# Rebalancing the three-stage batch pipeline: first-layer weight steps moved ahead, multiply steps split differently between the vector and pool engines, and bank fills reordered across tensor, scalar and vector streams

A Trainium2 kernel in raw Bass, reviewed for correctness before it was run.

## The reference

~~~python
import numpy as np
import jax
import jax.numpy as jnp
def _softmax(x, axis=-1):
    return jax.nn.softmax(x, axis=axis)
def _gelu(x):
    return jax.nn.gelu(x, approximate=True)
def _silu(x):
    return jax.nn.silu(x)
def _sigmoid(x):
    return jax.nn.sigmoid(x)
def _layernorm(x, axis=-1, eps=1e-05):
    m = jnp.mean(x, axis=axis, keepdims=True)
    v = jnp.var(x, axis=axis, keepdims=True)
    return (x - m) / jnp.sqrt(v + eps)
def _scatter_add(tgt, idx, src, axis=0):
    return tgt.at[idx].add(src)
def _segment_sum(src, seg, n):
    return jax.ops.segment_sum(src, seg, n)
kernel_name = 'mk_adj_seq_d2_adj_r2_c8966f'
def setup_inputs(seed: int=0):
    np.random.seed(seed)
    _w = jnp.asarray
    def _rec_inputs():
        import jax
        import jax.numpy as jnp
        _gk = jax.random.key(seed)
        x = -0.0005207 + 1.001 * jax.random.normal(jax.random.fold_in(_gk, 1), (16, 512, 256), jnp.float32)
        _w = (1.0 + jnp.arange(512, dtype=jnp.float32)) ** (-0.5)
        _w = _w / _w.mean()
        _pij = jnp.clip(0.00390625 * _w[:, None] * _w[None, :], 0.0, 1.0)
        _a = jax.random.uniform(jax.random.fold_in(_gk, 2), (16, 512, 512)) < _pij
        _a = jnp.logical_or(_a, jnp.swapaxes(_a, -1, -2))
        _a = jnp.logical_or(_a, jnp.eye(512, dtype=bool))
        _af = _a.astype(jnp.float32)
        _af = _af * jax.random.uniform(jax.random.fold_in(_gk, 3), (16, 512, 512), jnp.float32, 0.05, 5.22011)
        adj = _af
        return (x, adj)
    x, adj = _rec_inputs()
    def _L0_gnn_setup():
        import jax, jax.numpy as jnp
        import numpy as np
        EPS = 1e-06
        ALPHA = 0.2
        def layer_norm(x, g, b):
            mu = jnp.mean(x, axis=-1, keepdims=True)
            var = jnp.mean(jnp.square(x - mu), axis=-1, keepdims=True)
            return (x - mu) * jax.lax.rsqrt(var + EPS) * g + b
        def graph_attention(x, bias, W, a_src, a_dst):
            B, N, D = x.shape
            H, Dh = a_src.shape
            h = jnp.einsum('bnd,dhk->bhnk', x, W.reshape(D, H, Dh))
            s = jnp.einsum('bhnk,hk->bhn', h, a_src)
            t = jnp.einsum('bhnk,hk->bhn', h, a_dst)
            e = jax.nn.leaky_relu(s[:, :, :, None] + t[:, :, None, :], ALPHA)
            e = e + bias[:, None, :, :]
            attn = jax.nn.softmax(e, axis=-1)
            out = jnp.einsum('bhij,bhjk->bhik', attn, h)
            return out.transpose(0, 2, 1, 3).reshape(B, N, H * Dh)
        key = jax.random.key(seed)
        ks = jax.random.split(key, 8)
        B, N, D, H = (2, 1024, 256, 8)
        Dh = D // H
        sc = 1.0 / np.sqrt(D)
        return {'x': jax.random.normal(ks[0], (B, N, D), jnp.float32), 'bias': jax.random.normal(ks[1], (B, N, N), jnp.float32), 'W1': jax.random.normal(ks[2], (D, D), jnp.float32) * sc, 'a_src1': jax.random.normal(ks[3], (H, Dh), jnp.float32) * sc, 'a_dst1': jax.random.normal(ks[4], (H, Dh), jnp.float32) * sc, 'g1': jnp.ones((D,), jnp.float32), 'b1': jnp.zeros((D,), jnp.float32), 'W2': jax.random.normal(ks[5], (D, D), jnp.float32) * sc, 'a_src2': jax.random.normal(ks[6], (1, D), jnp.float32) * sc, 'a_dst2': jax.random.normal(ks[7], (1, D), jnp.float32) * sc, 'g2': jnp.ones((D,), jnp.float32), 'b2': jnp.zeros((D,), jnp.float32)}
    _L0_gnn_all = _L0_gnn_setup()
    _L0_gnn_in = {k: v for k, v in _L0_gnn_all.items() if k in ('W1', 'a_src1', 'a_dst1', 'g1', 'b1', 'W2', 'a_src2', 'a_dst2', 'g2', 'b2')}
    del _L0_gnn_all
    def _L1_gnn_setup():
        import jax, jax.numpy as jnp
        import numpy as np
        NUM_HEADS = 8
        EPS = 1e-09
        key = jax.random.key(seed)
        ks = jax.random.split(key, 8)
        B, N, D = (2, 1024, 256)
        s = 1.0 / np.sqrt(D)
        x = jax.random.normal(ks[0], (B, N, D), dtype=jnp.float32)
        adjacency = jax.random.uniform(ks[1], (B, N, N), dtype=jnp.float32)
        W_q = jax.random.normal(ks[2], (D, D), dtype=jnp.float32) * s
        W_k = jax.random.normal(ks[3], (D, D), dtype=jnp.float32) * s
        W_v = jax.random.normal(ks[4], (D, D), dtype=jnp.float32) * s
        b_q = jnp.zeros((D,), jnp.float32)
        b_k = jnp.zeros((D,), jnp.float32)
        b_v = jnp.zeros((D,), jnp.float32)
        w_g = jax.random.normal(ks[5], (2 * D,), dtype=jnp.float32) * (1.0 / np.sqrt(2 * D))
        b_g = jnp.zeros((), jnp.float32)
        return {'x': x, 'adjacency': adjacency, 'W_q': W_q, 'b_q': b_q, 'W_k': W_k, 'b_k': b_k, 'W_v': W_v, 'b_v': b_v, 'w_g': w_g, 'b_g': b_g}
    _L1_gnn_all = _L1_gnn_setup()
    _L1_gnn_in = {k: v for k, v in _L1_gnn_all.items() if k in ('W_q', 'b_q', 'W_k', 'b_k', 'W_v', 'b_v', 'w_g', 'b_g')}
    del _L1_gnn_all
    return {'x': x, 'adj': adj, 'L0_gnn_W1': _L0_gnn_in['W1'], 'L0_gnn_a_src1': _L0_gnn_in['a_src1'], 'L0_gnn_a_dst1': _L0_gnn_in['a_dst1'], 'L0_gnn_g1': _L0_gnn_in['g1'], 'L0_gnn_b1': _L0_gnn_in['b1'], 'L0_gnn_W2': _L0_gnn_in['W2'], 'L0_gnn_a_src2': _L0_gnn_in['a_src2'], 'L0_gnn_a_dst2': _L0_gnn_in['a_dst2'], 'L0_gnn_g2': _L0_gnn_in['g2'], 'L0_gnn_b2': _L0_gnn_in['b2'], 'L1_gnn_W_q': _L1_gnn_in['W_q'], 'L1_gnn_b_q': _L1_gnn_in['b_q'], 'L1_gnn_W_k': _L1_gnn_in['W_k'], 'L1_gnn_b_k': _L1_gnn_in['b_k'], 'L1_gnn_W_v': _L1_gnn_in['W_v'], 'L1_gnn_b_v': _L1_gnn_in['b_v'], 'L1_gnn_w_g': _L1_gnn_in['w_g'], 'L1_gnn_b_g': _L1_gnn_in['b_g']}
def reference(x, adj, L0_gnn_W1, L0_gnn_a_src1, L0_gnn_a_dst1, L0_gnn_g1, L0_gnn_b1, L0_gnn_W2, L0_gnn_a_src2, L0_gnn_a_dst2, L0_gnn_g2, L0_gnn_b2, L1_gnn_W_q, L1_gnn_b_q, L1_gnn_W_k, L1_gnn_b_k, L1_gnn_W_v, L1_gnn_b_v, L1_gnn_w_g, L1_gnn_b_g):
    import jax
    import jax.numpy as jnp
    def _L0_gnn_ref(x, bias, W1, a_src1, a_dst1, g1, b1, W2, a_src2, a_dst2, g2, b2):
        import jax, jax.numpy as jnp
        import numpy as np
        EPS = 1e-06
        ALPHA = 0.2
        def layer_norm(x, g, b):
            mu = jnp.mean(x, axis=-1, keepdims=True)
            var = jnp.mean(jnp.square(x - mu), axis=-1, keepdims=True)
            return (x - mu) * jax.lax.rsqrt(var + EPS) * g + b
        def graph_attention(x, bias, W, a_src, a_dst):
            B, N, D = x.shape
            H, Dh = a_src.shape
            h = jnp.einsum('bnd,dhk->bhnk', x, W.reshape(D, H, Dh))
            s = jnp.einsum('bhnk,hk->bhn', h, a_src)
            t = jnp.einsum('bhnk,hk->bhn', h, a_dst)
            e = jax.nn.leaky_relu(s[:, :, :, None] + t[:, :, None, :], ALPHA)
            e = e + bias[:, None, :, :]
            attn = jax.nn.softmax(e, axis=-1)
            out = jnp.einsum('bhij,bhjk->bhik', attn, h)
            return out.transpose(0, 2, 1, 3).reshape(B, N, H * Dh)
        attn_in = layer_norm(x, g1, b1)
        attn = graph_attention(attn_in, bias, W1, a_src1, a_dst1) + x
        attn_in2 = layer_norm(attn, g2, b2)
        out = graph_attention(attn_in2, bias, W2, a_src2, a_dst2) + attn
        return out
    def _L1_gnn_ref(x, adjacency, W_q, b_q, W_k, b_k, W_v, b_v, w_g, b_g):
        import jax, jax.numpy as jnp
        import numpy as np
        NUM_HEADS = 8
        EPS = 1e-09
        B, N, D = x.shape
        H = NUM_HEADS
        hd = D // H
        Q = (x @ W_q + b_q).reshape(B, N, H, hd)
        K = (x @ W_k + b_k).reshape(B, N, H, hd)
        V = (x @ W_v + b_v).reshape(B, N, H, hd)
        scores = jnp.einsum('bihd,bjhd->bhij', Q, K) / jnp.sqrt(jnp.float32(hd))
        a = x @ w_g[:D]
        c = x @ w_g[D:]
        soul_bias = a[:, :, None] + c[:, None, :] + b_g
        scores = scores + (soul_bias + jnp.log(adjacency + EPS))[:, None, :, :]
        attn = jax.nn.softmax(scores, axis=-1)
        out = jnp.einsum('bhij,bjhd->bihd', attn, V).reshape(B, N, D)
        return out + x
    x = _L0_gnn_ref(x, adj, L0_gnn_W1, L0_gnn_a_src1, L0_gnn_a_dst1, L0_gnn_g1, L0_gnn_b1, L0_gnn_W2, L0_gnn_a_src2, L0_gnn_a_dst2, L0_gnn_g2, L0_gnn_b2)
    x = _L1_gnn_ref(x, adj, L1_gnn_W_q, L1_gnn_b_q, L1_gnn_W_k, L1_gnn_b_k, L1_gnn_W_v, L1_gnn_b_v, L1_gnn_w_g, L1_gnn_b_g)
    return x
_drawn_inputs = setup_inputs
def setup_inputs(seed=0):
    import zlib
    import numpy as np
    out = dict(_drawn_inputs(seed))
    spreads = {'L0_gnn_g1': (1.0, 0.2),
     'L0_gnn_b1': (0.0, 0.1),
     'L0_gnn_g2': (1.0, 0.2),
     'L0_gnn_b2': (0.0, 0.1),
     'L1_gnn_b_q': (0.0, 0.296),
     'L1_gnn_b_k': (0.0, 0.8),
     'L1_gnn_b_v': (0.0, 0.1)}
    factors = {}
    for name, (base, spread) in spreads.items():
        noise = np.random.default_rng([zlib.crc32(name.encode()), seed]).standard_normal(out[name].shape)
        drawn = base * np.exp(spread * noise) if base else spread * noise
        out[name] = jnp.asarray(drawn.astype(out[name].dtype))
    for name, factor in factors.items():
        out[name] = (out[name] * factor).astype(out[name].dtype)
    return out
~~~

## The kernel before

This version passed the check below.

Parts that the change does not touch are left out, as marked.

~~~python
from contextlib import ExitStack
import concourse.bass as bass
from concourse import mybir
F32 = mybir.dt.float32
F32R = mybir.dt.float32r
ALU = mybir.AluOpType
ACT = mybir.ActivationFunctionType
AX_X = mybir.AxisListType.X
P = 128
START = 3
class Batch:
    def __init__(self, register, shift=0):
        self.register, self.shift = register, shift
    def count(self, per_batch, more=0):
        return self.register * per_batch + (self.shift * per_batch + more + START)
class Banks:
    def __init__(self, fills, size, filled, emptied):
        self.fills, self.size, self.filled, self.emptied = fills, size, filled, emptied
        self.number = {key: n for n, (key, _) in enumerate(fills)}
        self.by = {key: engine for key, engine in fills}
        self.total = {e: sum(engine == e for _, engine in fills) for e in emptied}
    def bank(self, key):
# ... lines 23 to 33 left out
        n = self.number[key] - self.size
        if n >= 0:
            self.wait_emptied(pe, b, self.fills[n][0])
        else:
            last = max(m for m in range(len(self.fills)) if m % self.size == self.bank(key))
            later = [engine for _, engine in self.fills[last:]]
            pe.wait_ge(self.emptied[later[0]], b.count(self.total[later[0]], 1 - later.count(later[0])))
def two_gat_layers_then_biased_attention(
    nc, x, adj, W1, a_src1, a_dst1, g1, b1, W2, a_src2, a_dst2, g2, b2,
    W_q, b_q, W_k, b_k, W_v, b_v, w_g, b_g, out,
):
    B, N, D = x.shape
    H, DH = a_src1.shape
    IT = N // P
    KT = D // P
    QUADS = H // 4
    HALF = DH // QUADS
    SCALE = float(DH) ** -0.5
    LN_EPS = 1e-6
    ADJ_EPS = 1e-9
    SLOPE = 0.2
    A_BUFS, B_BUFS = 2, 3
    assert DH == 32 and D == 256 and N == 512 and KT == QUADS == 2
    STEPS = [(q, jt) for q in range(QUADS) for jt in range(IT)]
    NS = len(STEPS)
    DVE_STEPS = [5, 7]
    POOL_STEPS = [n for n in range(NS) if n not in DVE_STEPS]
    A_PROBS = NS + 1
    with ExitStack() as ctx:
        def sb(name, shape, dt=F32):
            return ctx.enter_context(nc.sbuf_tensor(name, shape, dt))
        def ps(name, shape):
            return ctx.enter_context(nc.psum_tensor(name, shape, F32))
        ident = sb("ident", [P, P])
        select_head = sb("select_head", [P, H, P], F32R)
        ones = sb("ones", [P, QUADS, DH])
        minus_half = sb("minus_half", [P, IT])
        w1 = sb("w1", [P, KT, D])
        w2 = sb("w2", [P, KT, D])
        wq = sb("wq", [P, KT, D])
        wk = sb("wk", [P, KT, D])
        wv = sb("wv", [P, KT, D])
        wg = sb("wg", [P, KT, 64])
        wa1 = sb("wa1", [P, KT, 64])
        wa2 = sb("wa2", [P, KT, 64])
        gb = sb("gb", [P, 4, KT])
        qk_bias = sb("qk_bias", [P, 3, KT])
        bv = sb("bv", [P, D])
        bg = sb("bg", [64, 1])
        x_rows = sb("x_rows", [P, IT, D])
        adj_rows = sb("adj_rows", [P, IT, N])
        neg_adj_max = sb("neg_adj_max", [P, IT])
        exp_adj_t = sb("exp_adj_t", [P, IT, N])
        stats = sb("stats", [P, IT, 6])
# ... lines 88 to 141 left out
        def sem(name):
            return ctx.enter_context(nc.semaphore(name))
# ... lines 144 to 163 left out
        var_ready = counted("var_ready")
        rstd_ready = counted("rstd_ready")
        normed_ready = counted("normed_ready")
        t_max_ready = counted("t_max_ready")
        exp_rows_ready = counted("exp_rows_ready")
        g_split = counted("g_split")
        probs_a_ready = counted("probs_a_ready")
        probs_a_used = counted("probs_a_used")
        rows2_filled = counted("rows2_filled")
        rows2_emptied = counted("rows2_emptied")
        heads_a_emptied = counted("heads_a_emptied")
        x2_ready = counted("x2_ready")
        x3_ready = counted("x3_ready")
        parts_split = counted("parts_split")
        probs_b_vec = counted("probs_b_vec")
        probs_b_pool = counted("probs_b_pool")
        probs_b_used = counted("probs_b_used")
        heads_b_emptied = counted("heads_b_emptied")
        out_ready = counted("out_ready")
        stats_ready = counted("stats_ready")
        mean_ready = counted("mean_ready")
        target_max_found = counted("target_max_found")
        recip_2_ready = counted("recip_2_ready")
        front_fills = [(("feat", 0, m), "act") for m in range(KT)] + [(("st", 0), "act")] \
            + [(("exp_t", jt), "act") for jt in range(IT)] + [(("cols", 0), "act")] \
            + [(("h", 0, n), "vec") for n in range(2)] + [(("g", h), "act") for h in range(H)]
        A = Banks(
            [(("den",), "vec")] + [(("back", n), "vec") for n in range(2)]
            + [(("feat", 1, m), "act") for m in range(KT)] + [(("st", 1), "act")]
            + [(("h", 1, n), "vec") for n in range(2)] + [(("cols", 1), "act"), (("g2",), "act")]
            + front_fills + [(("adj_t", jt), "act") for jt in range(IT)],
            2, counted("a_filled"), {"act": counted("a_emptied_act"), "vec": counted("a_emptied_vec")})
        A0 = Banks(front_fills, 2, counted("first_filled"),
                   {"act": counted("first_emptied_act"), "vec": counted("first_emptied_vec")})
        def max_fills(heads):
            return [(("max", h, it), "vec") for h in heads for it in range(IT)]
        def score_fills(steps):
            return [(("score", n, g), "act") for n in steps for g in range(4)]
        MAX_AND_SCORES = max_fills(range(4)) + [(("max_t", 0), "act")] + max_fills((4,)) + score_fills((0,)) \
            + max_fills((5,)) + score_fills((1,)) + max_fills((6,)) + score_fills((2,)) + max_fills((7,)) \
            + [(("max_t", 1), "act")] + score_fills(range(3, NS))
        Bb = Banks(
            [(("feat", m), "act") for m in range(KT)] + [(("q", m), "act") for m in range(KT)]
            + [(("k", m), "act") for m in range(KT)] + [(("ac",), "act")] + [(("v", n), "vec") for n in range(2)]
            + MAX_AND_SCORES
            + [(("den",), "vec")] + [(("back", n), "vec") for n in range(2)],
            2, counted("b_filled"), {"act": counted("b_emptied_act"), "vec": counted("b_emptied_vec")})
        def bank_a(ring, key):
            return ring_a[:, ring.bank(key), :]
        def bank_b(key):
            return ring_b[:, Bb.bank(key), :]
# ... lines 215 to 232 left out
        N_WEIGHT_LOADS = len(weight_loads) + len(late_loads)
        CONSTS = 18
        STACK_DMAS = 4 * 6 + 4
        VEC_STEPS = 2 * (2 + 1) + IT
# ... lines 237 to 317 left out
        def _(pool):
# ... lines 319 to 338 left out
            def inverse_deviation(b, layer):
                pool.wait_ge(var_ready, b.count(2, layer + 1))
                pool.tensor_tensor(rstd[:, layer, :], var_eps[:, layer, :], minus_half[:],
                                   ALU.pow).then_inc(rstd_ready, 1)
            def multiply(b, n):
                Bb.wait_emptied(pool, b, ("score", n, 3))
                p = probs_b[:, n % B_BUFS, :, :]
# ... lines 346 to 352 left out
            def pair(n, a, b):
                inverse_deviation(a, 1)
                inverse_deviation(n, 0)
                for s in POOL_STEPS:
                    multiply(b, s)
            def last(b):
                for n in POOL_STEPS:
                    multiply(b, n)
            loop(pool, first, pair, last)
        @block.scalar
        def _(act):
# ... lines 364 to 374 left out
            def exp_adjacency(b, before):
                act.wait_ge(adj_max_ready, b.count(IT, IT))
                if before is not None:
                    act.wait_ge(probs_a_used, before.count(A_PROBS, NS))
                for it in range(IT):
                    nc.scalar.activation(exp_adj[:, it, :], adj_rows[:, it, :], ACT.Exp,
# ... lines 381 to 387 left out
            def factor_rows(ring, r, b, layer):
# ... lines 389 to 397 left out
                nc.scalar.activation(fc_rows[32:32 + heads, :], bank[32:32 + heads, :], ACT.Exp,
                                     bias=t_max[32:32 + heads, 2:3], scale=-(1.0 - SLOPE)).then_inc(ring.emptied["act"], 1)
            def factor_columns(ring, r, layer):
                ring.wait_filled(act, r, ("cols", layer))
                nc.scalar.activation(fc_cols[:, layer, :, :],
                                     bank_a(ring, ("cols", layer)).rearrange("p (t c) -> p t c", c=P)[:, :, 0:64],
                                     ACT.Copy).then_inc(ring.emptied["act"], 1)
            def g_everywhere(ring, r, h):
                ring.wait_filled(act, r, ("g", h))
                nc.scalar.activation(g_all[:, h, :], bank_a(ring, ("g", h)), ACT.Copy).then_inc(ring.emptied["act"], 1)
# ... lines 408 to 420 left out
            def adjacency_turned(b, multiplied):
                if multiplied is not None:
                    act.wait_ge(probs_b_vec, multiplied.count(len(DVE_STEPS), len(DVE_STEPS)))
                    act.wait_ge(probs_b_pool, multiplied.count(len(POOL_STEPS), len(POOL_STEPS)))
                for jt in range(IT):
# ... lines 426 to 453 left out
            def exp_scores(b, n):
                if n >= B_BUFS:
                    act.wait_ge(probs_b_used, b.count(NS, n - B_BUFS + 1))
                else:
                    act.wait_ge(probs_b_used, b.count(NS))
                for g in range(4):
                    Bb.wait_filled(act, b, ("score", n, g))
                    nc.scalar.activation(probs_b[:, n % B_BUFS, g, :], bank_b(("score", n, g)),
                                         ACT.Exp).then_inc(b_done, 1)
            def b_heads(b, q):
                act.wait_ge(probs_b_used, b.count(NS, (q + 1) * IT))
                nc.scalar.activation(num_b[:, q, :], heads_b[:, 0, :], ACT.Copy).then_inc(heads_b_emptied, 1)
                if q == QUADS - 1:
                    nc.scalar.activation(den_b, heads_b[:, 1, :], ACT.Copy).then_inc(heads_b_emptied, 1)
            def front(ring, r, n, before):
# ... lines 469 to 471 left out
                exp_adjacency_turned(ring, r, n)
                factor_columns(ring, r, 0)
                for h in range(H):
                    g_everywhere(ring, r, h)
            def b_front(b):
                b_features(b)
                q_or_k(b, "q")
                keep_x3(b)
                q_or_k(b, "k")
                gate_rows(b)
            def first(a, n):
                front(A0, a, a, None)
                a_heads(a, 0)
                a_heads(a, 1)
                a_features(A, a, 1)
                factor_rows(A, a, a, 1)
                factor_columns(A, a, 1)
                g_everywhere_2(a)
                front(A, a, n, a)
                a_heads(n, 0)
                adjacency_turned(a, None)
            def pair(n, a, b):
                b_front(b)
                a_heads(a, 1)
                exp_adjacency(n, a)
                a_features(A, a, 1)
                factor_rows(A, a, a, 1)
                factor_columns(A, a, 1)
                g_everywhere_2(a)
                a_features(A, a, 0)
                factor_rows(A, a, n, 0)
                exp_adjacency_turned(A, a, n)
                factor_columns(A, a, 0)
                maxima(b, 0)
                exp_scores(b, 0)
                for h in range(H):
                    g_everywhere(A, a, h)
                exp_scores(b, 1)
                exp_scores(b, 2)
                maxima(b, 1)
                exp_scores(b, 3)
                exp_scores(b, 4)
                a_heads(n, 0)
                b_heads(b, 0)
                exp_scores(b, 5)
                exp_scores(b, 6)
                exp_scores(b, 7)
                adjacency_turned(a, b)
                b_heads(b, 1)
            def last(b):
                b_front(b)
                maxima(b, 0)
                for n in range(3):
                    exp_scores(b, n)
                maxima(b, 1)
                for n in range(3, 6):
                    exp_scores(b, n)
                b_heads(b, 0)
                exp_scores(b, 6)
                exp_scores(b, 7)
                b_heads(b, 1)
            loop(act, first, pair, last)
        @block.vector
        def _(dve):
            dve.wait_ge(consts_made, CONSTS)
            nc.vector.tensor_copy(select_head[:], select_f32).then_inc(rounded_consts, 1)
            nc.vector.memset(g_hl[:].bitcast(F32), 0.0)
            nc.vector.memset(wa1[:], 0.0)
            nc.vector.memset(wa2[:], 0.0).then_inc(vec_cleared, 1)
            dve.wait_ge(weights_loaded, 16 * N_WEIGHT_LOADS)
            dve.wait_ge(vec_cleared, 1)
            n = 0
            for layer, (w, wa, heads) in enumerate(((w1, wa1, H), (w2, wa2, 1))):
                for side in range(2):
                    for k in range(KT):
# ... lines 547 to 554 left out
                        n += 1
            a_done, b_done = A.emptied["vec"], Bb.emptied["vec"]
            def layer_norm(b, layer):
                rows = x_rows if layer == 0 else x2
# ... lines 559 to 584 left out
            def target_maximum(ring, r, b, layer):
# ... lines 586 to 589 left out
                dve.wait_ge(target_max_found, b.count(2, layer + 1))
                nc.vector.tensor_scalar(t_max[32:32 + heads, 1:2], t_max[32:32 + heads, 0:1], -1.0, None, ALU.mult)
                nc.vector.tensor_scalar(t_max[32:32 + heads, 2:3], t_max[32:32 + heads, 0:1], 1.0 - SLOPE, None,
                                        ALU.mult)
                nc.vector.tensor_scalar(t_max[0:heads, 2:3], t_max[32:32 + heads, 0:1], 1.0 - SLOPE, None,
                                        ALU.mult).then_inc(t_max_ready, 1)
            def g_low_part(b, layer):
                heads = H if layer == 0 else 1
                dve.wait_ge(exp_rows_ready, b.count(2, layer + 1))
                nc.vector.tensor_tensor(g_hl[96:96 + heads, :], fc_rows[64:64 + heads, :],
                                        g_hl[64:64 + heads, :].bitcast(F32), ALU.subtract).then_inc(g_split, 1)
            def values_1(ring, r):
                ring.wait_emptied(dve, r, ("cols", 0))
                c = fc_cols[:, 0, :, 0:H].unsqueeze(3)
                for q in range(QUADS):
                    hs = slice(4 * q, 4 * q + 4)
                    nc.vector.tensor_copy(c1[:, :, hs, q * HALF:(q + 1) * HALF],
                                          c[:, :, hs, :].broadcast_to((P, IT, 4, HALF)))
                for n in range(2):
                    ring.wait_filled(dve, r, ("h", 0, n))
                    nc.vector.tensor_tensor(v1[:, 2 * n:2 * n + 2, :, :], as_heads(as_rows(bank_a(ring, ("h", 0, n)))),
                                            c[:, 2 * n:2 * n + 2, :, :].broadcast_to((P, 2, H, DH)),
                                            ALU.mult).then_inc(ring.emptied["vec"], 1)
            def weights_1(ring, r, b, n):
                q, jt = STEPS[n]
                if n == 0:
                    ring.wait_emptied(dve, r, ("g", H - 1))
                if n >= A_BUFS:
                    dve.wait_ge(probs_a_used, b.count(A_PROBS, n - A_BUFS + 1))
                elif n == 0:
                    dve.wait_ge(probs_a_used, b.count(A_PROBS))
                for g in range(4):
                    h = 4 * q + g
                    ins = nc.vector.scalar_tensor_tensor(
                        probs_a[:, n % A_BUFS, g, :], g_all[:, h, :], fc_cols[:, 0, jt, 32 + h:33 + h],
                        exp_adj_t[:, jt, :], ALU.max, ALU.mult)
                ins.then_inc(probs_a_ready, 1)
            def heads_reciprocal(ring, b, bank, recip, done):
                ring.wait_filled(dve, b, ("den",))
                nc.vector.reciprocal(recip[:].rearrange("p t q g -> p t g q"),
                                     bank.rearrange("p (t g q r) -> p t g q r", t=IT, g=4, q=QUADS)[:, :, :, :, 0]
                                     ).then_inc(done, 1)
                ring.wait_emptied(dve, b, ("den",))
            def normalised_rows(ring, b, n, bank, recip, into, done):
                ring.wait_filled(dve, b, ("back", n))
                nc.vector.tensor_tensor(as_heads(into[:, 2 * n:2 * n + 2, :]), as_heads(as_rows(bank)),
                                        recip[:, 2 * n:2 * n + 2, :, :].rearrange("p t q g -> p t (q g)").unsqueeze(3)
                                        .broadcast_to((P, 2, H, DH)), ALU.mult).then_inc(done, 1)
            def first_layer_rows(b):
                heads_reciprocal(A, b, bank_a(A, ("den",)), recip_a, a_done)
                dve.wait_ge(x3_ready, b.count(1))
                for n in range(2):
# ... lines 642 to 658 left out
            def weights_2(b):
                A.wait_emptied(dve, b, ("g2",))
                dve.wait_ge(probs_a_used, b.count(A_PROBS, NS))
                for jt in range(IT):
                    ins = nc.vector.scalar_tensor_tensor(
                        probs_a[:, NS % A_BUFS, jt, :], g_2[:], fc_cols[:, 1, jt, 32:33],
                        exp_adj_t[:, jt, :], ALU.max, ALU.mult)
                ins.then_inc(probs_a_ready, 1)
            def second_layer_rows(b, it):
                if it < IT - 1:
                    dve.wait_ge(rows2_filled, b.count(IT - 1, it + 1))
# ... lines 670 to 693 left out
            def maxima(b, h, tiles=range(IT)):
                for it in tiles:
                    Bb.wait_filled(dve, b, ("max", h, it))
                    nc.vector.tensor_reduce(row_max[:, it, h:h + 1], bank_b(("max", h, it)),
                                            AX_X, ALU.max).then_inc(b_done, 1)
            def multiply(b, n):
                Bb.wait_emptied(dve, b, ("score", n, 3))
                p = probs_b[:, n % B_BUFS, :, :]
# ... lines 702 to 712 left out
            def first(a, n):
                for it in range(IT):
                    adjacency_maxima(a, it)
                layer_norm(a, 0)
                normalise(a, 0)
                target_maximum(A0, a, a, 0)
                g_low_part(a, 0)
                values_1(A0, a)
                for s in range(NS):
                    weights_1(A0, a, a, s)
                first_layer_rows(a)
                layer_norm(a, 1)
                for it in range(IT):
                    adjacency_maxima(n, it)
                normalise(a, 1)
                target_maximum(A, a, a, 1)
                g_low_part(a, 1)
                raw_values_2(a)
                values_2(a)
                weights_2(a)
                layer_norm(n, 0)
                normalise(n, 0)
                target_maximum(A, a, n, 0)
                g_low_part(n, 0)
                for it in range(IT):
                    second_layer_rows(a, it)
                values_1(A, a)
                for s in range(IT):
                    weights_1(A, a, n, s)
            def pair(n, a, b):
                def weights(s):
                    weights_1(A, b, a, s)
                weights(4)
                weights(5)
                split_q(b)
                weights(6)
                split_k_and_gates(b)
                weights(7)
                values_3(b)
                for it in range(IT):
                    adjacency_maxima(n, it)
                first_layer_rows(a)
                layer_norm(a, 1)
                maxima(b, 0, (0, 1))
                normalise(a, 1)
                layer_norm(n, 0)
                maxima(b, 0, (2, 3))
                normalise(n, 0)
                target_maximum(A, a, a, 1)
                maxima(b, 1, (0, 1))
                g_low_part(a, 1)
                raw_values_2(a)
                values_2(a)
                weights_2(a)
                maxima(b, 1, (2, 3))
                target_maximum(A, a, n, 0)
                maxima(b, 2, (0, 1))
                g_low_part(n, 0)
                second_layer_rows(a, 0)
                maxima(b, 2, (2, 3))
                second_layer_rows(a, 1)
                maxima(b, 3, (0, 1))
                second_layer_rows(a, 2)
                maxima(b, 3, (2, 3))
                second_layer_rows(a, 3)
                maxima(b, 4)
                values_1(A, a)
                maxima(b, 5)
                weights_1(A, a, n, 0)
                maxima(b, 6)
                weights_1(A, a, n, 1)
                maxima(b, 7)
                weights_1(A, a, n, 2)
                weights_1(A, a, n, 3)
                multiply(b, 5)
                multiply(b, 7)
                attention_rows(b)
            def last(b):
                split_q(b)
                split_k_and_gates(b)
                values_3(b)
                for h in range(H):
                    maxima(b, h)
                for n in DVE_STEPS:
                    multiply(b, n)
                attention_rows(b)
            loop(dve, first, pair, last)
        @block.tensor
        def _(pe):
            pe.wait_ge(consts_made, CONSTS)
            pe.wait_ge(rounded_consts, 1)
            pe.wait_ge(wa_ready, 8)
            pe.wait_ge(stack_consts, 16 * (2 + N // P))
            def turn(bank, rows, m, it):
                return nc.tensor.transpose(bank[:, it * P:(it + 1) * P], rows[:, it, m * P:(m + 1) * P], ident[:])
            def a_features(ring, r, b, layer):
                for m in range(KT):
                    ring.wait_free(pe, r, ("feat", layer, m))
                    for it in range(IT):
                        if m == 0:
# ... lines 813 to 824 left out
            def turn_exp_adjacency(ring, r, b):
                for jt in range(IT):
# ... lines 827 to 831 left out
                    mm.then_inc(ring.filled, 1)
            def factor_columns(ring, r, layer):
                ring.wait_free(pe, r, ("cols", layer))
                ring.wait_emptied(pe, r, ("st", layer))
# ... lines 836 to 839 left out
            def rows_times(ring, r, key, bank, features, w, n):
# ... lines 841 to 846 left out
                mm.then_inc(ring.filled, 1)
            def values_1(ring, r, halves=(0, 1)):
                for n in halves:
                    rows_times(ring, r, ("h", 0, n), bank_a(ring, ("h", 0, n)), feat_b, w1, n)
            def values_2(b):
                for n in range(2):
                    rows_times(A, b, ("h", 1, n), bank_a(A, ("h", 1, n)), feat_a, w2, n)
            def g_everywhere(ring, r, b, h):
                ring.wait_free(pe, r, ("g", h))
                if h == 0:
# ... lines 857 to 864 left out
            def four_heads(banks, probs, n, which, stationary):
                q, jt = STEPS[n]
                for g in range(4):
                    mm = nc.tensor.matmul(
                        banks[32 * g:32 * g + 32, which, :], stationary(q, jt, 4 * q + g), probs[:, g, :],
                        start=(n == 0 if which else jt == 0), stop=(n == NS - 1 if which else jt == IT - 1),
                        tile_position=(0, 32 * g))
                return mm
            def a_numerators(ring, r, b, n):
                pe.wait_ge(probs_a_ready, b.count(A_PROBS, n + 1))
                if n == 0:
# ... lines 876 to 879 left out
                four_heads(heads_a, probs_a[:, n % A_BUFS, :, :], n, 0, lambda q, jt, h: v1[:, jt, h, :])
            def a_denominators(n):
                four_heads(heads_a, probs_a[:, n % A_BUFS, :, :], n, 1,
                           lambda q, jt, h: c1[:, jt, h, :]).then_inc(probs_a_used, 1)
            def a_step(ring, r, b, n):
                a_numerators(ring, r, b, n)
                a_denominators(n)
            def turn_back(ring, b, bank_of, numerators, denominators):
                ring.wait_free(pe, b, ("den",))
# ... lines 889 to 892 left out
                for n in range(2):
# ... lines 894 to 899 left out
                    mm.then_inc(ring.filled, 1)
            def a_back(b):
                pe.wait_ge(heads_a_emptied, b.count(QUADS + 1, QUADS + 1))
                turn_back(A, b, lambda key: bank_a(A, key), num_a, den_a)
            def second_layer(b, tiles=range(IT)):
                if 0 in tiles:
                    pe.wait_ge(probs_a_ready, b.count(A_PROBS, A_PROBS))
                for it in tiles:
                    if it >= 2:
                        pe.wait_ge(rows2_emptied, b.count(IT, it - 1))
                    for jt in range(IT):
                        mm = nc.tensor.matmul(heads_a[:, it % 2, 0:D + 2],
                                              probs_a[:, NS % A_BUFS, jt, it * P:(it + 1) * P],
                                              v2[:, jt, :], start=(jt == 0), stop=(jt == IT - 1))
                    mm.then_inc(rows2_filled if it < IT - 1 else probs_a_used, 1)
# ... lines 915 to 948 left out
            def maxima(b, h, tiles=range(IT)):
                if h == 0 and 0 in tiles:
                    pe.wait_ge(stacks_loaded, b.count(16 * STACK_DMAS, 16 * STACK_DMAS))
                for it in tiles:
                    Bb.wait_free(pe, b, ("max", h, it))
                    nc.tensor.matmul(bank_b(("max", h, it)), q_stack[0:104, h, it * P:(it + 1) * P],
                                     k_stack[0:104, h, :], start=True, stop=True).then_inc(Bb.filled, 1)
            def turn_maxima(b, q):
                Bb.wait_emptied(pe, b, ("max", 4 * q + 3, IT - 1))
                Bb.wait_free(pe, b, ("max_t", q))
# ... lines 959 to 961 left out
                mm.then_inc(Bb.filled, 1)
            def scores(b, n, heads=range(4)):
                q, jt = STEPS[n]
                if jt == 0 and 0 in heads:
                    pe.wait_ge(max_loaded, b.count(16 * QUADS, 16 * q + 16))
                for g in heads:
                    Bb.wait_free(pe, b, ("score", n, g))
                    nc.tensor.matmul(bank_b(("score", n, g)), k_stack[:, 4 * q + g, jt * P:(jt + 1) * P],
                                     q_stack[:, 4 * q + g, :], start=True, stop=True).then_inc(Bb.filled, 1)
            def b_numerators(b, n):
                if n == 0:
                    pe.wait_ge(heads_b_emptied, b.count(QUADS + 1))
                    Bb.wait_emptied(pe, b, ("v", 1))
                if n == IT:
                    pe.wait_ge(heads_b_emptied, b.count(QUADS + 1, 1))
                if n in DVE_STEPS:
                    pe.wait_ge(probs_b_vec, b.count(len(DVE_STEPS), DVE_STEPS.index(n) + 1))
                else:
                    pe.wait_ge(probs_b_pool, b.count(len(POOL_STEPS), POOL_STEPS.index(n) + 1))
                four_heads(heads_b, probs_b[:, n % B_BUFS, :, :], n, 0,
                           lambda q, jt, h: v3[:, jt, h * DH:(h + 1) * DH])
            def b_denominators(n):
                four_heads(heads_b, probs_b[:, n % B_BUFS, :, :], n, 1,
                           lambda q, jt, h: ones[:, q, :]).then_inc(probs_b_used, 1)
            def b_step(b, n):
                b_numerators(b, n)
                b_denominators(n)
            def b_back(b):
                pe.wait_ge(heads_b_emptied, b.count(QUADS + 1, QUADS + 1))
                turn_back(Bb, b, bank_b, num_b, den_b)
            def front(ring, r, n):
                a_features(ring, r, n, 0)
                source_and_target(ring, r, 0)
                turn_exp_adjacency(ring, r, n)
                factor_columns(ring, r, 0)
                values_1(ring, r)
                for h in range(H):
                    g_everywhere(ring, r, n, h)
            def first(a, n):
                front(A0, a, a)
                A0.wait_emptied(pe, a, ("g", H - 1))
                for s in range(NS):
                    a_step(A0, a, a, s)
                a_back(a)
                a_features(A, a, a, 1)
                source_and_target(A, a, 1)
                values_2(a)
                factor_columns(A, a, 1)
                g_everywhere_2(a)
                a_features(A, a, n, 0)
                source_and_target(A, a, 0)
                turn_exp_adjacency(A, a, n)
                second_layer(a)
                factor_columns(A, a, 0)
                values_1(A, a)
                for h in range(H):
                    g_everywhere(A, a, n, h)
                for s in range(IT):
                    a_step(A, a, n, s)
                turn_adjacency(a)
            def pair(n, a, b):
                b_features(b)
                queries_or_keys(b, "q", wq)
                a_step(A, b, a, 4)
                queries_or_keys(b, "k", wk)
                a_step(A, b, a, 5)
                gates(b)
                values_3(b)
                a_step(A, b, a, 6)
                a_step(A, b, a, 7)
                a_back(a)
                maxima(b, 0, (0, 1))
                a_features(A, a, a, 1)
                maxima(b, 0, (2, 3))
                source_and_target(A, a, 1)
                maxima(b, 1, (0, 1))
                values_2(a)
                factor_columns(A, a, 1)
                g_everywhere_2(a)
                a_features(A, a, n, 0)
                maxima(b, 1, (2, 3))
                source_and_target(A, a, 0)
                maxima(b, 2, (0, 1))
                turn_exp_adjacency(A, a, n)
                second_layer(a, (0,))
                maxima(b, 2, (2, 3))
                second_layer(a, (1,))
                maxima(b, 3, (0, 1))
                factor_columns(A, a, 0)
                second_layer(a, (2,))
                maxima(b, 3, (2, 3))
                second_layer(a, (3,))
                turn_maxima(b, 0)
                maxima(b, 4, (0, 1))
                values_1(A, a, (0,))
                maxima(b, 4, (2, 3))
                values_1(A, a, (1,))
                scores(b, 0, (0, 1))
                g_everywhere(A, a, n, 0)
                g_everywhere(A, a, n, 1)
                scores(b, 0, (2, 3))
                g_everywhere(A, a, n, 2)
                g_everywhere(A, a, n, 3)
                maxima(b, 5, (0, 1))
                g_everywhere(A, a, n, 4)
                g_everywhere(A, a, n, 5)
                maxima(b, 5, (2, 3))
                g_everywhere(A, a, n, 6)
                g_everywhere(A, a, n, 7)
                scores(b, 1, (0, 1))
                a_numerators(A, a, n, 0)
                scores(b, 1, (2, 3))
                a_denominators(0)
                maxima(b, 6, (0, 1))
                b_numerators(b, 0)
                maxima(b, 6, (2, 3))
                b_denominators(0)
                scores(b, 2, (0, 1))
                a_numerators(A, a, n, 1)
                scores(b, 2, (2, 3))
                a_denominators(1)
                maxima(b, 7, (0, 1))
                b_numerators(b, 1)
                maxima(b, 7, (2, 3))
                b_denominators(1)
                turn_maxima(b, 1)
                scores(b, 3, (0, 1))
                a_numerators(A, a, n, 2)
                scores(b, 3, (2, 3))
                a_denominators(2)
                b_step(b, 2)
                scores(b, 4, (0, 1))
                a_numerators(A, a, n, 3)
                scores(b, 4, (2, 3))
                a_denominators(3)
                b_step(b, 3)
                for s in range(5, NS):
                    scores(b, s, (0, 1))
                    b_numerators(b, s - 1)
                    scores(b, s, (2, 3))
                    b_denominators(s - 1)
                b_step(b, NS - 1)
                turn_adjacency(a)
                b_back(b)
            def last(b):
                b_features(b)
                queries_or_keys(b, "q", wq)
                queries_or_keys(b, "k", wk)
                gates(b)
                values_3(b)
                for h in range(4):
                    maxima(b, h)
                turn_maxima(b, 0)
                maxima(b, 4)
                scores(b, 0)
                maxima(b, 5)
                scores(b, 1)
                maxima(b, 6)
                scores(b, 2)
                b_step(b, 0)
                maxima(b, 7)
                turn_maxima(b, 1)
                for n in range(3, NS + 2):
                    if n < NS:
                        scores(b, n)
                    b_step(b, n - 2)
                b_back(b)
            loop(pe, first, pair, last)
_INS = ["x", "adj", "L0_gnn_W1", "L0_gnn_a_src1", "L0_gnn_a_dst1", "L0_gnn_g1", "L0_gnn_b1", "L0_gnn_W2",
        "L0_gnn_a_src2", "L0_gnn_a_dst2", "L0_gnn_g2", "L0_gnn_b2", "L1_gnn_W_q", "L1_gnn_b_q", "L1_gnn_W_k",
        "L1_gnn_b_k", "L1_gnn_W_v", "L1_gnn_b_v", "L1_gnn_w_g", "L1_gnn_b_g"]
def kernel(**inputs):
# ... lines 1134 to 1139 left out
    for name in _INS:
# ... lines 1141 to 1144 left out
        args.append(nc.dram_tensor(f"in_{name}_dram", a.shape, _mybir.dt.from_np(a.dtype), kind="ExternalInput").ap())
    shape = inputs["x"].shape
    args.append(nc.dram_tensor("out_0_dram", shape, _mybir.dt.float32, kind="ExternalOutput").ap())
# ... lines 1148 to 1151 left out
~~~

## The change

The change evens out the load between consecutive trips of the software pipeline. Six rather than four first-layer weight steps of the next batch run in the previous trip (`AHEAD = 6`), and the vector engine takes three of the third-layer multiplies instead of two. The `g` fills of the first four heads move ahead of the `h` fills, so that weight step 0 needs only those four heads. The tensor, scalar and vector streams are reordered to match, so second-layer work and the turn-back of the first layer start sooner in each trip.

~~~diff
--- before.py
+++ after.py
@@ -55,11 +55,12 @@
     A_BUFS, B_BUFS = 2, 3
     assert DH == 32 and D == 256 and N == 512 and KT == QUADS == 2
     STEPS = [(q, jt) for q in range(QUADS) for jt in range(IT)]
     NS = len(STEPS)
-    DVE_STEPS = [5, 7]
+    DVE_STEPS = [4, 6, 7]
     POOL_STEPS = [n for n in range(NS) if n not in DVE_STEPS]
     A_PROBS = NS + 1
+    AHEAD = 6
     with ExitStack() as ctx:
         def sb(name, shape, dt=F32):
             return ctx.enter_context(nc.sbuf_tensor(name, shape, dt))
         def ps(name, shape):
@@ -185,9 +186,10 @@
         target_max_found = counted("target_max_found")
         recip_2_ready = counted("recip_2_ready")
         front_fills = [(("feat", 0, m), "act") for m in range(KT)] + [(("st", 0), "act")] \
             + [(("exp_t", jt), "act") for jt in range(IT)] + [(("cols", 0), "act")] \
-            + [(("h", 0, n), "vec") for n in range(2)] + [(("g", h), "act") for h in range(H)]
+            + [(("g", h), "act") for h in range(4)] + [(("h", 0, n), "vec") for n in range(2)] \
+            + [(("g", h), "act") for h in range(4, H)]
         A = Banks(
             [(("den",), "vec")] + [(("back", n), "vec") for n in range(2)]
             + [(("feat", 1, m), "act") for m in range(KT)] + [(("st", 1), "act")]
             + [(("h", 1, n), "vec") for n in range(2)] + [(("cols", 1), "act"), (("g2",), "act")]
@@ -501,11 +503,13 @@
                 a_features(A, a, 0)
                 factor_rows(A, a, n, 0)
                 exp_adjacency_turned(A, a, n)
                 factor_columns(A, a, 0)
+                for h in range(4):
+                    g_everywhere(A, a, h)
                 maxima(b, 0)
                 exp_scores(b, 0)
-                for h in range(H):
+                for h in range(4, H):
                     g_everywhere(A, a, h)
                 exp_scores(b, 1)
                 exp_scores(b, 2)
                 maxima(b, 1)
@@ -515,10 +519,10 @@
                 b_heads(b, 0)
                 exp_scores(b, 5)
                 exp_scores(b, 6)
                 exp_scores(b, 7)
+                b_heads(b, 1)
                 adjacency_turned(a, b)
-                b_heads(b, 1)
             def last(b):
                 b_front(b)
                 maxima(b, 0)
                 for n in range(3):
@@ -611,10 +615,10 @@
                                             c[:, 2 * n:2 * n + 2, :, :].broadcast_to((P, 2, H, DH)),
                                             ALU.mult).then_inc(ring.emptied["vec"], 1)
             def weights_1(ring, r, b, n):
                 q, jt = STEPS[n]
-                if n == 0:
-                    ring.wait_emptied(dve, r, ("g", H - 1))
+                if jt == 0:
+                    ring.wait_emptied(dve, r, ("g", 4 * q + 3))
                 if n >= A_BUFS:
                     dve.wait_ge(probs_a_used, b.count(A_PROBS, n - A_BUFS + 1))
                 elif n == 0:
                     dve.wait_ge(probs_a_used, b.count(A_PROBS))
@@ -736,19 +740,17 @@
                 g_low_part(n, 0)
                 for it in range(IT):
                     second_layer_rows(a, it)
                 values_1(A, a)
-                for s in range(IT):
+                for s in range(AHEAD):
                     weights_1(A, a, n, s)
             def pair(n, a, b):
                 def weights(s):
                     weights_1(A, b, a, s)
-                weights(4)
-                weights(5)
+                weights(6)
                 split_q(b)
-                weights(6)
+                weights(7)
                 split_k_and_gates(b)
-                weights(7)
                 values_3(b)
                 for it in range(IT):
                     adjacency_maxima(n, it)
                 first_layer_rows(a)
@@ -765,27 +767,30 @@
                 values_2(a)
                 weights_2(a)
                 maxima(b, 1, (2, 3))
                 target_maximum(A, a, n, 0)
+                second_layer_rows(a, 0)
+                g_low_part(n, 0)
                 maxima(b, 2, (0, 1))
-                g_low_part(n, 0)
-                second_layer_rows(a, 0)
+                second_layer_rows(a, 1)
                 maxima(b, 2, (2, 3))
-                second_layer_rows(a, 1)
+                second_layer_rows(a, 2)
                 maxima(b, 3, (0, 1))
-                second_layer_rows(a, 2)
+                second_layer_rows(a, 3)
                 maxima(b, 3, (2, 3))
-                second_layer_rows(a, 3)
                 maxima(b, 4)
                 values_1(A, a)
+                weights_1(A, a, n, 0)
                 maxima(b, 5)
-                weights_1(A, a, n, 0)
+                weights_1(A, a, n, 1)
                 maxima(b, 6)
-                weights_1(A, a, n, 1)
+                weights_1(A, a, n, 2)
                 maxima(b, 7)
-                weights_1(A, a, n, 2)
                 weights_1(A, a, n, 3)
-                multiply(b, 5)
+                multiply(b, 4)
+                weights_1(A, a, n, 4)
+                multiply(b, 6)
+                weights_1(A, a, n, 5)
                 multiply(b, 7)
                 attention_rows(b)
             def last(b):
                 split_q(b)
@@ -993,10 +998,12 @@
                 a_features(ring, r, n, 0)
                 source_and_target(ring, r, 0)
                 turn_exp_adjacency(ring, r, n)
                 factor_columns(ring, r, 0)
+                for h in range(4):
+                    g_everywhere(ring, r, n, h)
                 values_1(ring, r)
-                for h in range(H):
+                for h in range(4, H):
                     g_everywhere(ring, r, n, h)
             def first(a, n):
                 front(A0, a, a)
                 A0.wait_emptied(pe, a, ("g", H - 1))
@@ -1012,25 +1019,25 @@
                 source_and_target(A, a, 0)
                 turn_exp_adjacency(A, a, n)
                 second_layer(a)
                 factor_columns(A, a, 0)
+                for h in range(4):
+                    g_everywhere(A, a, n, h)
                 values_1(A, a)
-                for h in range(H):
+                for h in range(4, H):
                     g_everywhere(A, a, n, h)
-                for s in range(IT):
+                for s in range(AHEAD):
                     a_step(A, a, n, s)
                 turn_adjacency(a)
             def pair(n, a, b):
                 b_features(b)
                 queries_or_keys(b, "q", wq)
-                a_step(A, b, a, 4)
+                a_step(A, b, a, 6)
                 queries_or_keys(b, "k", wk)
-                a_step(A, b, a, 5)
+                a_step(A, b, a, 7)
                 gates(b)
+                a_back(a)
                 values_3(b)
-                a_step(A, b, a, 6)
-                a_step(A, b, a, 7)
-                a_back(a)
                 maxima(b, 0, (0, 1))
                 a_features(A, a, a, 1)
                 maxima(b, 0, (2, 3))
                 source_and_target(A, a, 1)
@@ -1040,35 +1047,34 @@
                 g_everywhere_2(a)
                 a_features(A, a, n, 0)
                 maxima(b, 1, (2, 3))
                 source_and_target(A, a, 0)
+                second_layer(a, (0,))
                 maxima(b, 2, (0, 1))
+                second_layer(a, (1,))
                 turn_exp_adjacency(A, a, n)
-                second_layer(a, (0,))
                 maxima(b, 2, (2, 3))
-                second_layer(a, (1,))
+                second_layer(a, (2,))
+                factor_columns(A, a, 0)
                 maxima(b, 3, (0, 1))
-                factor_columns(A, a, 0)
-                second_layer(a, (2,))
-                maxima(b, 3, (2, 3))
                 second_layer(a, (3,))
-                turn_maxima(b, 0)
-                maxima(b, 4, (0, 1))
-                values_1(A, a, (0,))
-                maxima(b, 4, (2, 3))
-                values_1(A, a, (1,))
-                scores(b, 0, (0, 1))
                 g_everywhere(A, a, n, 0)
                 g_everywhere(A, a, n, 1)
-                scores(b, 0, (2, 3))
+                maxima(b, 3, (2, 3))
                 g_everywhere(A, a, n, 2)
                 g_everywhere(A, a, n, 3)
-                maxima(b, 5, (0, 1))
+                turn_maxima(b, 0)
+                values_1(A, a, (0,))
+                maxima(b, 4, (0, 1))
+                values_1(A, a, (1,))
+                maxima(b, 4, (2, 3))
+                scores(b, 0, (0, 1))
                 g_everywhere(A, a, n, 4)
                 g_everywhere(A, a, n, 5)
-                maxima(b, 5, (2, 3))
+                scores(b, 0, (2, 3))
                 g_everywhere(A, a, n, 6)
                 g_everywhere(A, a, n, 7)
+                maxima(b, 5)
                 scores(b, 1, (0, 1))
                 a_numerators(A, a, n, 0)
                 scores(b, 1, (2, 3))
                 a_denominators(0)
@@ -1094,14 +1100,23 @@
                 a_numerators(A, a, n, 3)
                 scores(b, 4, (2, 3))
                 a_denominators(3)
                 b_step(b, 3)
-                for s in range(5, NS):
-                    scores(b, s, (0, 1))
-                    b_numerators(b, s - 1)
-                    scores(b, s, (2, 3))
-                    b_denominators(s - 1)
-                b_step(b, NS - 1)
+                scores(b, 5, (0, 1))
+                b_numerators(b, 4)
+                scores(b, 5, (2, 3))
+                b_denominators(4)
+                scores(b, 6, (0, 1))
+                a_numerators(A, a, n, 4)
+                scores(b, 6, (2, 3))
+                a_denominators(4)
+                b_step(b, 5)
+                scores(b, 7, (0, 1))
+                a_numerators(A, a, n, 5)
+                scores(b, 7, (2, 3))
+                a_denominators(5)
+                b_step(b, 6)
+                b_step(b, 7)
                 turn_adjacency(a)
                 b_back(b)
             def last(b):
                 b_features(b)
~~~

## The check

The check is the build for the chip, then a run in the instruction-level simulator with its race detector on. The run must end, and the outputs must be finite and agree with the reference within bounds. The ways it can end:

A. it passes
B. a data race: two accesses to the same memory (SBUF, PSUM or DRAM) that nothing orders, a PSUM bank conflict among them
C. a semaphore race: a wait that different increments can meet, or an increment or clear that is not ordered with a wait and can change what the wait sees
D. deadlock or hang: instructions wait on each other for ever, whether the build finds the cycle, the simulator stops, or the run times out
E. NaN or inf turns up in an output or on the way
F. wrong values: finite, but they differ from the reference by more than the check allows
G. a read of memory that was never written or still holds another tile's data, or an access out of bounds
H. the build refuses the kernel: no space, an operand or instruction that the hardware rules do not allow, or a check of the builder such as low-precision accumulation
I. the chip stops the program with an error

## The review, before the run

**Fill order of ring A.** `front_fills` is now feat, st, exp_t, cols, g0–3, h0–1, g4–7. PE issues that order in `front`, `first` and `pair`. ACT drains its share as cols, g0–3, g4–7, and DVE drains h0, h1. The ring has 10 + 18 + 4 = 32 fills, so the two-bank parity holds from trip to trip. Safe.

**Fill order of ring Bb.** PE still issues max 0–3, max_t 0, max 4, score 0, max 5 and so on. Safe.

**`g_all` and the split wait.** `ring.wait_emptied(dve, r, ("g", 4 * q + 3))` covers heads 0–3 at step 0 and heads 4–7 at step 4. Steps 6 and 7, run in the next trip, have `jt != 0` and reuse that proof. New `g_all` writes follow `target_maximum(A, a, n, 0)` on DVE, which comes after `weights(7)`. Safe.

**`probs_a` slots.** Step s waits for `probs_a_used` to reach s−1, and every such PE step comes earlier. Step 4 reuses the numerator bank after `a_heads(n, 0)`. ACT runs that after `exp_scores(b, 4)`, and it needs only `a_denominators(3)`. No cycle here.

**`probs_b` split.** Both lists feed `len(...)` and `.index(n)`, so the counts become 3 and 5 per batch. `multiply(b, 4)` comes before PE's need at `b_numerators(b, 4)`. The interleaving of 4/6/7 with weight steps 4/5 closes without a cycle.

**ACT tail.** `b_heads(b, 1)` now precedes `adjacency_turned(a, b)`. PE runs `b_step(b, 7)` before `turn_adjacency(a)`, so the orders agree.

**Start of `pair`: least trust.** PE now runs `gates(b)`, `a_back(a)`, `values_3(b)`. Before the change `values_3(b)` came ahead of `a_back(a)`. DVE still runs `values_3(b)`, then four `adjacency_maxima`, then `first_layer_rows(a)`.

- `a_back(a)` calls `turn_back`, which fills `den`, `("back", 0)` and `("back", 1)`. These are fills 0, 1 and 2 of a ring of size 2.
- For `("back", 1)`, `wait_free` computes `n = 2 - 2 = 0` and waits until `den` of batch a is emptied. The call inside the loop of `turn_back` is not shown, but bank 0 cannot be reused safely without it.
- `den` is marked `"vec"`. Its only release is the reciprocal in `heads_reciprocal`, called from `first_layer_rows(a)`. It is the first of seven vector releases for batch a (den, back×2, h1×2, h0×2), so no earlier increment can meet the wait.
- DVE reaches `first_layer_rows(a)` only after `values_3(b)`. The `("v", n)` fills are also marked `"vec"`, so that routine must wait for `("v", 0)`, the eighth Bb fill of batch b.
- Only seven Bb fills of batch b exist by then: feat×2, q×2, k×2 and ac. The eighth is PE's `values_3(b)`, which sits behind `a_back(a)`.

PE therefore waits for DVE to release `den`, while DVE waits for PE to fill `v`. Each engine has its own instruction stream, as the Trainium skill's architecture page says, and runs it in order, so neither can step past its wait. ACT cannot break the cycle: `a_heads(a, 1)` lets `a_back` begin but does not empty `den`. The old order filled both `v` banks before `a_back`, so DVE could drain them and go on.

The stall comes in the first `pair` trip. `first` has no such crossing: there `first_layer_rows(a)` follows the weight steps directly and no third layer is running.

**Shapes, dtypes, numerics.** No operand, tile shape or formula changes. The accumulation flags still depend on `n` and `jt`, and the steps keep their order.

Chances: A 3%, B 2%, C 1%, D 91%, E 0.5%, F 1%, G 0.5%, H 0.5%, I 0.5%.

Forecast: D.

## The result

The version deadlocked.

~~~text
DeadlockException: Deadlock detected!
simulate(): machine quiescent with 15 timeline(s) still parked — deadlock:
  core 0 I-1296: parked on SemWait { wait: SyncWait { sync_type: semaphore, id: 145, ant_name: Some("b_filled"), wait_mode: sem_ge_reg, wait_value: None, wait_reg: Some("DVE_tmp_1293") }, receive_overhead_ns: 7 }
  core 0 I-1298: parked on DeviceAcquire { device: Engine { engine: DVE, component: WAIT_STAGE }, role: OTHER, parts: DeviceParts { mask: 65535, mode: 0 } }
  core 0 I-2284: parked on DeviceAcquire { device: Engine { engine: PE, component: WAIT_STAGE }, role: OTHER, parts: DeviceParts { mask: 65535, mode: 0 } }
  core 0 I-2284: parked on SemWait { wait: SyncWait { sync_type: semaphore, id: 141, ant_name: Some("a_emptied_vec"), wait_mode: sem_ge_reg, wait_value: None, wait_reg: Some("PE_tmp_2281") }, receive_overhead_ns: 29 }
  core 0 I-2285: parked on DeviceAcquire { device: Engine { engine: PE, component: WAIT_STAGE }, role: OTHER, parts: DeviceParts { mask: 65535, mode: 0 } }
  core 0 I-2286: parked on DeviceAcquire { device: Engine { engine: PE, component: WAIT_STAGE }, role: OTHER, parts: DeviceParts { mask: 65535, mode: 0 } }
  core 0 I-2287: parked on DeviceAcquire { device: Engine { engine: PE, component: WAIT_STAGE }, role: OTHER, parts: DeviceParts { mask: 65535, mode: 0 } }
  core 0 I-2289: parked on DeviceAcquire { device: Engine { engine: PE, component: WAIT_STAGE }, role: OTHER, parts: DeviceParts { mask: 65535, mode: 0 } }
  core 0 I-3328: parked on SemWait { wait: SyncWait { sync_type: semaphore, id: 127, ant_name: Some("x2_ready"), wait_mode: sem_ge_reg, wait_value: None, wait_reg: Some("SP_tmp_186") }, receive_overhead_ns: 0 }
  core 0 I-352: parked on SemWait { wait: SyncWait { sync_type: semaphore, id: 116, ant_name: Some("var_ready"), wait_mode: sem_ge_reg, wait_value: None, wait_reg: Some("Pool_tmp_349") }, receive_overhead_ns: 35 }
  core 0 I-354: parked on DeviceAcquire { device: Engine { engine: Pool, component: WAIT_STAGE }, role: OTHER, parts: DeviceParts { mask: 65535, mode: 0 } }
  core 0 I-581: parked on SemWait { wait: SyncWait { sync_type: semaphore, id: 114, ant_name: Some("adj_max_ready"), wait_mode: sem_ge_reg, wait_value: None, wait_reg: Some("Activation_tmp_578") }, receive_overhead_ns: 4 }
  Core 0: PE waits for DVE, DVE waits for PE.
  The program has branches, so an instruction said to be still to come may never run.
[cut]
~~~

## The repair

A later version passed the same check. Against the failing version:

~~~diff
--- before.py
+++ after.py
@@ -744,22 +744,22 @@
                 for s in range(AHEAD):
                     weights_1(A, a, n, s)
             def pair(n, a, b):
                 def weights(s):
                     weights_1(A, b, a, s)
                 weights(6)
                 split_q(b)
                 weights(7)
                 split_k_and_gates(b)
-                values_3(b)
                 for it in range(IT):
                     adjacency_maxima(n, it)
                 first_layer_rows(a)
+                values_3(b)
                 layer_norm(a, 1)
                 maxima(b, 0, (0, 1))
                 normalise(a, 1)
                 layer_norm(n, 0)
                 maxima(b, 0, (2, 3))
                 normalise(n, 0)
                 target_maximum(A, a, a, 1)
                 maxima(b, 1, (0, 1))
                 g_low_part(a, 1)
~~~

## Which parts matter

Each of these was run through the same check:

- only the part of the repair at lines 753 to 753 (from `values_3(b)`) of the failing version: deadlocked, as before
- only the part of the repair at lines 757 to 757 (from `layer_norm(a, 1)`) of the failing version: deadlocked, as before

## Why

The fault is a crossing of two hand-ordered streams in `pair`.

**PE order.** The change makes the tensor stream run `gates(b)`, then `a_back(a)`, then `values_3(b)`. Before it, `values_3(b)` came ahead of `a_back(a)`.

**DVE order.** The vector stream still runs `values_3(b)`, then the four `adjacency_maxima(n, it)`, then `first_layer_rows(a)`.

**What PE waits for.** `a_back(a)` calls `turn_back`, which fills `den`, `("back", 0)` and `("back", 1)`. These are fills 0, 1 and 2 of ring A, which has two banks.
- For fills 0 and 1, `n = self.number[key] - self.size` is negative. The else branch then looks at fills 30 and 31, `("adj_t", 2)` and `("adj_t", 3)`, both marked `"act"`.
- For fill 2, `n` is 0, so PE waits until the vector engine has emptied `den`. Of the waits for these three fills, it is the first on the vector semaphore.
- In the vector stream, the release of `den` stands in `heads_reciprocal`, called from `first_layer_rows(a)`, after `values_3(b)`.

**What DVE waits for.** `("v", 0)` is fill 7 of ring Bb, after feat×2, q×2, k×2 and ac. It is the ring's first fill marked `"vec"`. In the tensor stream, `values_3(b)` fills it, after `a_back(a)`.

So DVE stands in `values_3(b)`, waiting for a fill that PE issues later. PE stands in `a_back(a)`, waiting for a release that DVE issues later.

The report agrees: I-2284 on PE is parked on `a_emptied_vec`, I-1296 on DVE on `b_filled`, and the tool adds "PE waits for DVE, DVE waits for PE". The other semaphore waits in the printed report fit DVE standing still:
- Activation waits on `adj_max_ready`, in line with `exp_adjacency(n, a)`.
- Pool waits on `var_ready`, in line with `inverse_deviation(a, 1)`.
- SP waits on `x2_ready`. Its stream is not printed.

**The repair.** It moves `values_3(b)` in the vector stream behind `first_layer_rows(a)`. DVE now empties `den` and the `back` banks without needing any `v` fill. PE leaves `a_back(a)`, fills both `v` banks, and DVE drains them. Both engines then take third-layer values and first-layer rows in the same order. This removes the cycle itself; no wait is dropped or weakened.

**The two halves of the move.** Neither works alone, and both runs deadlocked.
- Inserting the second call leaves the first `values_3(b)` ahead of `first_layer_rows(a)`, so the same cycle stands.
- Deleting the first call leaves the `v` banks of `pair` undrained. `("max", 0, 0)` is fill 9 of Bb and needs fill 7, `("v", 0)`, emptied. PE would stop there, with DVE waiting in `maxima(b, 0, (0, 1))`. That place is deduced from the code; the reports of the two part runs are not printed.

**Not involved.** `AHEAD = 6`, `DVE_STEPS = [4, 6, 7]`, the new `front_fills` order, the split `("g", 4 * q + 3)` wait, the earlier `b_heads(b, 1)` and the reordered second layer all remain in the version that passed.

Putting PE's `values_3(b)` back ahead of `a_back(a)` should break the same cycle. That is not run.

**Not settled.** The bodies of `values_3(b)` and the loop in `turn_back` are left out, and the report, as far as it is printed, names no source line and no trip number. By the code, the crossing already blocks the first `pair` trip.

## On a chip

It would hang on a chip too: PE and DVE would each wait for a semaphore count that only a later instruction of the other brings about. This rests on the code and on the Trainium skill's page "Debugging Trainium Hangs", which gives an unsatisfiable set of semaphore waits as a cause of kernel hangs. No chip run is shown.

## The review in hindsight

The review was right in both cause and letter. The deciding step was to read the start of `pair` in two streams side by side and notice that PE's order of `values_3(b)` and `a_back(a)` had changed while DVE's order of the matching calls had not: "DVE still runs `values_3(b)`, then four `adjacency_maxima`, then `first_layer_rows(a)`."

It then made both waits concrete with ring numbers. `("back", 1)` needs `den` emptied, because 2 − 2 = 0, and only seven Bb fills exist before `("v", 0)`. The report shows exactly those two semaphores, `a_emptied_vec` on PE and `b_filled` on DVE.

It also ruled out help from a third engine, "ACT cannot break the cycle". The report bears this out: Activation is parked on `adj_max_ready`, which itself waits on DVE's progress.

It said openly that the `wait_free` call inside the loop of `turn_back` is not printed, and argued from the reuse of bank 0 instead. The result shows no real flaw in the review.

## What to carry to other kernels

When calls are reordered in one engine's hand-written stream, lay the matching calls of every other engine beside it. Two blocks that two engines take in opposite order deadlock if each engine, inside its own first block, must receive something that the other gives only in its matching block, which the other runs second. In a small ring, compute for each moved fill which earlier fill must be emptied and where in the other stream that release stands. Here a three-fill block on two banks could not finish without its consumer, so it could not run ahead of the block the consumer was still waiting for.
